# A change to a kernel

A Trainium2 kernel in Tile for eight cores. Each change is traced through the code before it is run; then its result is given, and at the end why.

## The inputs

From the reference program:

~~~python
kernel_name = 'mk_adaln_ffn_d1_seqx_r2_ff45a4'
~~~

The reference program's inputs, by name, type and shape, before any split over the cores:

~~~text
x: bfloat16 [32, 128, 2048]
cond_128: bfloat16 [32, 128]
fside_S_0: bfloat16 [128]
L0_cond_weight: bfloat16 [128, 32, 9]
L0_cond_c_weight: bfloat16 [128, 128]
L0_ffn_gate: bfloat16 [8, 16]
L0_ffn_kernel: bfloat16 [2048, 2048]
L0_ffn_bias: bfloat16 [2048]
L0_ffn_lora_A: bfloat16 [16, 32, 2048]
L0_ffn_lora_B: bfloat16 [16, 2048, 32]
L0_ffn_lora_A_shared: bfloat16 [32, 2048]
L0_ffn_lora_B_shared: bfloat16 [2048, 32]
~~~

## The kernel

This version passes the check below.

~~~python
from contextlib import ExitStack
from itertools import zip_longest
import ml_dtypes
import numpy as np
import concourse.bass as bass
import concourse.tile as tile
from concourse import mybir
from concourse.libnrt import PhysicalAddress, logical_to_physical_core_id
from concourse.masks import make_identity
from concourse.replica_groups import get_dma_mask_from_physical
BF16 = mybir.dt.bfloat16
F32 = mybir.dt.float32
ADD = mybir.AluOpType.add
MULT = mybir.AluOpType.mult
ENG = mybir.EngineType
GROUPS = [list(range(8))]
def input_shard_spec():
    every = ("core_a", "core_b", "hbm")
    return {
        "x": (every, None, None),
        "cond_128": (every, None),
        "L0_ffn_lora_A": (None, every, None),
        "L0_ffn_lora_B": (None, every, None),
        "L0_ffn_lora_A_shared": (every, None),
        "L0_ffn_lora_B_shared": (every, None),
    }
def _route(arm):
    rank = arm.logical % 8
    first = arm.logical - rank
    phys = [logical_to_physical_core_id(first + r, arm.node_id_4) for r in range(8)]
    pa = PhysicalAddress.from_phys(phys[0], node_id=arm.node_id_4)
    return rank, pa, [get_dma_mask_from_physical(p, phys[0]) for p in phys]
def kernel(tc, ins, outs):
    nc = tc.nc
    x = ins["x"]
    out = outs[0]
    NB, L, CB, PAD = 4, 2048, 4, 4
    diag = np.zeros((128, 24), np.float32)
    for p in range(128):
        diag[p, p % 8] = 1.0
        if p < 64:
            diag[p, 8 + p % 4] = 1.0
    for q in range(4):
        diag[64 + q, 12 + q] = 1.0
    for v in range(8):
        diag[96 + v, 16 + v] = 1.0
    diag_d = nc.inline_tensor(diag, name="lora_diag")
    spread = np.zeros((16, 256), np.float32)
    for a in range(16):
        spread[a, 8 * a : 8 * a + 8] = 1.0
        spread[a, 128 + 4 * a : 132 + 4 * a] = 1.0
    spread_d = nc.inline_tensor(spread.astype(ml_dtypes.bfloat16), name="lora_spread")
    with (
        ExitStack() as stack,
        tc.sbuf_pool(name="keep", bufs=1) as keep,
        tc.sbuf_pool(name="wpool", bufs=3) as wpool,
    ):
        x_pad = keep.tile([128, NB, PAD + L + 20], BF16, name="x_pad")
        x_nat = x_pad[:, :, PAD : PAD + L]
        hT = keep.tile([128, 16, NB * 128], BF16, name="hT")
        AT = keep.tile([128, 16, 2, 32], BF16, name="AT")
        AxZ = keep.tile([128, 128], BF16, name="AxZ")
        BT = keep.tile([128, L], BF16, name="BT")
        AxT = keep.tile([128, 2, 128], BF16, name="AxT")
        biasB = keep.tile([128, L], BF16, name="biasB")
        kern = ins["L0_ffn_kernel"][:, :].rearrange("(b B i) m -> b B i m", B=4, i=4)
        wt = [None] * CB
        def load_w(cb, eng, dst):
            loads = [
                eng.dma_start(out=dst[:, B], in_=kern[:, B, :, cb * 512 : (cb + 1) * 512]) for B in range(4)
            ]
            return loads[0]
        def new_w(cb):
            wt[cb] = wpool.tile([128, 4, 4, 512], BF16, name="wt")
        def prefetch_w(cb, after=None):
            new_w(cb)
            first = load_w(cb, nc.sync, wt[cb])
            if after is not None:
                tc.add_manual_dep(
                    first.ins, after.ins.name,
                    mybir.DependencyInfo(mybir.DependencyClass.Sync, mybir.DependencyReason.DATA),
                    reason="other transfers go first",
                )
        pmain = stack.enter_context(tc.psum_pool(name="pmain", bufs=4))
        ps1 = stack.enter_context(tc.psum_pool(name="ps1", bufs=4))
        def new_acc():
            return pmain.tile([128, 512], F32, name="pm")
        def main_mm(ps, cb, n, k0, k1, lo=0, hi=512, start=False, stop=False):
            mms = [
                nc.tensor.matmul(
                    ps[:, lo:hi],
                    lhsT=hT[:, kt, n * 128 : (n + 1) * 128],
                    rhs=wt[cb][:, kt // 4, kt % 4, lo:hi],
                    start=start and kt == k0,
                    stop=stop and kt == k1 - 1,
                )
                for kt in range(k0, k1)
            ]
            return mms[0]
        def low_rank(cb, accs, start, stop):
            for ps, n, lo, hi in accs:
                rows = slice(64 * (n % 2), 64 * (n % 2) + 64)
                nc.tensor.matmul(
                    ps[:, lo:hi],
                    lhsT=AxT[rows, n // 2, :],
                    rhs=BT[rows, cb * 512 + lo : cb * 512 + hi],
                    start=start,
                    stop=stop,
                )
        def add_bias(cb, n):
            cols = slice(cb * 512, (cb + 1) * 512)
            nc.vector.tensor_tensor(out=x_nat[:, n, cols], in0=x_nat[:, n, cols], in1=biasB[:, cols], op=ADD)
        def add_x(ps, cb, n, lo=0, hi=512):
            xs = x_nat[:, n, cb * 512 + lo : cb * 512 + hi]
            nc.vector.tensor_tensor(out=xs, in0=ps[:, lo:hi], in1=xs, op=ADD)
        ready = [None] * (CB + 1)
        def prepare(cb):
            if cb == CB:
                return
            accs = []
            for i, (_, n, lo, hi) in enumerate([p for p in pieces if p[0] == cb]):
                ps = ps1.tile([128, 512], F32, name="ps") if cb != 2 and i < 4 else new_acc()
                accs.append((ps, n, lo, hi))
            even = [a for a in accs if a[1] % 2 == 0]
            odd = [a for a in accs if a[1] % 2 == 1]
            order = [a for pair in zip_longest(odd, even) for a in pair if a is not None]
            low_rank(cb, order, True, False)
            ready[cb] = accs
        LAST = CB - 1, NB - 1
        cuts = {(CB - 1, 1): [0, 256, 512], (CB - 1, 2): [0, 256, 512], LAST: [0, 256]}
        pieces = []
        for cb in range(CB):
            for n in range(NB):
                at = cuts.get((cb, n), [0, 512])
                pieces += [(cb, n, lo, hi) for lo, hi in zip(at, at[1:])]
        stage = keep.tile([128, 2, 128], BF16, name="stage")
        x_stage = keep.tile([128, 2, 128], BF16, name="x_stage")
        def prepare_stage():
            add_bias(*LAST)
            for j in range(2):
                for h in range(2):
                    at = LAST[0] * 512 + 256 + 128 * h
                    nc.gpsimd.tensor_copy(
                        out=x_stage[64 * h : 64 * h + 64, j], in_=x_nat[64 * j : 64 * j + 64, LAST[1], at : at + 128]
                    )
        def compute_stage(j):
            cb, n = LAST
            ps = new_acc()
            tokens = slice(n * 128 + 64 * j, n * 128 + 64 * j + 64)
            for kt in range(-1, 16):
                for h in range(2):
                    lo = 256 + 128 * h
                    if kt < 0:
                        lhsT, rhs = AxZ[:, 64 * j : 64 * j + 64], BT[:, cb * 512 + lo : cb * 512 + lo + 128]
                    else:
                        lhsT, rhs = hT[:, kt, tokens], wt[cb][:, kt // 4, kt % 4, lo : lo + 128]
                    nc.tensor.matmul(
                        ps[64 * h : 64 * h + 64, 0:128], lhsT=lhsT, rhs=rhs, start=kt < 0, stop=kt == 15
                    )
            nc.vector.tensor_tensor(out=stage[:, j], in0=ps[:, 0:128], in1=x_stage[:, j], op=ADD)
        steps = []
        for p in pieces:
            cb, n, lo, hi = p
            mid = (lo + hi) // 2
            if cb == CB - 1 and hi - lo == 512:
                parts = [(cb, n, lo, mid, 0, 128), (cb, n, mid, hi, 0, 128)]
            elif (cb, n) == LAST:
                parts = [(*p, r, r + 32) for r in range(0, 128, 32)]
            elif cb == CB - 1 and n == NB - 2 and lo:
                parts = [(*p, 0, 64), (*p, 64, 128)]
            else:
                parts = [(*p, 0, 128)]
            for q in parts:
                rows = [q[4], q[5]] if q[5] - q[4] != 64 else [q[4], q[4] + 32, q[5]]
                stores = [(*q[:4], p0, p1) for p0, p1 in zip(rows, rows[1:])]
                steps.append(([(q, None)], [(q[2], q[3], 0, 128, None)] if q[4] == 0 else [], stores))
        cb, n = LAST
        for j, rows in enumerate(([0, 64], [64, 96, 128])):
            own = [(256 + 128 * h, 384 + 128 * h, 64 * j, 64 * j + 64, stage[64 * h : 64 * h + 64, j]) for h in range(2)]
            for p0, p1 in zip(rows, rows[1:]):
                at = p0 - 64 * j
                sends = [
                    ((cb, n, 256 + 128 * h, 384 + 128 * h, p0, p1), stage[64 * h + at : 64 * h + at + p1 - p0, j])
                    for h in range(2)
                ]
                steps.append((sends, own, [(cb, n, 256, 512, r, r + 32) for r in range(p0, p1, 32)]))
                own = []
        ov = out[:, :, :].rearrange("(r n) o m -> n o r m", n=NB)
        def deliver(cc, sems, lands, part, late):
            def landing(cb, n):
                return land[cb % (CB - 1)], n
            for arm in tc.SwitchCoreId([ENG.Pool, ENG.SP, ENG.Activation], n=256):
                rank, pa, masks = _route(arm)
                if rank == 0:
                    cc.wait_entry_barrier(synchronizes=lands)
                    each = sum(m.bit_count() for m in masks[1:])
                turn = 0
                for u, (sends, own, stores) in enumerate(part):
                    if rank != 0:
                        for (cb, n, lo, hi, p0, p1), src in sends:
                            spot, t = landing(cb, n)
                            if src is None:
                                src = x_nat[p0:p1, n, cb * 512 + lo : cb * 512 + hi]
                            cc.remote_dma(
                                spot[p0:p1, t, rank - 1, lo:hi],
                                src,
                                remote_sem=sems[u],
                                pid=pa.pnc,
                                routing_id=pa.rid,
                                dma_engine_mask=masks[rank],
                            )
                        continue
                    cb, n = stores[0][:2]
                    for lo, hi, p0, p1, src in own:
                        cols = slice(cb * 512 + lo, cb * 512 + hi)
                        nc.gpsimd.dma_start(
                            out=ov[n][p0:p1, 0, cols], in_=x_nat[p0:p1, n, cols] if src is None else src
                        )
                    got = []
                    for (cb, n, lo, hi, p0, p1), _ in sends:
                        spot, t = landing(cb, n)
                        got.append(spot[p0:p1, t, :, lo:hi])
                    cc.wait_inc(sems[u], each * len(sends), acquire=got)
                    for cb, n, lo, hi, p0, p1 in stores:
                        turn += 1
                        store = nc.gpsimd if not late else (nc.scalar if turn % 2 else nc.sync)
                        spot, t = landing(cb, n)
                        store.dma_start(
                            out=ov[n][p0:p1, 1:8, cb * 512 + lo : cb * 512 + hi], in_=spot[p0:p1, t, :, lo:hi]
                        )
        def compute(cb):
            if cb == 1:
                prefetch_w(3)
            for i, (ps, n, lo, hi) in enumerate(ready[cb]):
                if lo == 0 and (cb, n) != LAST:
                    add_bias(cb, n)
                last = i == len(ready[cb]) - 1
                half = 8 if last else 16
                main_mm(ps, cb, n, 0, half, lo, hi, stop=half == 16)
                if last:
                    prepare(cb + 1)
                    main_mm(ps, cb, n, half, 16, lo, hi, stop=True)
                add_x(ps, cb, n, lo, hi)
        with (
            tc.sbuf_pool(name="p1", bufs=1) as p1,
            ExitStack() as open_here,
        ):
            open_here.enter_context(
                tc.manual_schedule(engines={ENG.PE, ENG.Activation, ENG.DVE, ENG.SP, ENG.Pool})
            )
            XS = 1056
            w_sb = p1.tile([128, 32, 9], BF16, name="w_sb")
            nc.sync.dma_start(out=w_sb[:], in_=ins["L0_cond_weight"][:, :, :])
            nc.scalar.dma_start(out=x_nat[:, 0, 0:XS], in_=x[0, :, 0:XS])
            nc.sync.dma_start(out=x_nat[:, 0, XS:], in_=x[0, :, XS:])
            cw_sb = p1.tile([128, 128], BF16, name="cw_sb")
            nc.gpsimd.dma_start(out=cw_sb[:], in_=ins["L0_cond_c_weight"][:, :])
            condT = p1.tile([128, NB], BF16, name="condT")
            nc.scalar.dma_start(out=condT[:], in_=ins["cond_128"][:, :].rearrange("n d -> d n"))
            dummy = p1.tile([128, 512], BF16, name="dummy")
            nc.vector.memset(dummy[:], 0.0)
            warm = p1.tile([1, 8], F32, name="warm")
            nc.vector.memset(warm[:], 0.0)
            nc.scalar.copy(out=warm[:], in_=warm[:])
            ident = keep.tile([128, 128], BF16, name="ident")
            make_identity(nc, ident[:])
            nc.vector.memset(AxZ[0:64, :], 0.0)
            nc.vector.memset(x_pad[:, :, 0:PAD], 0.0)
            nc.vector.memset(x_pad[:, :, PAD + L :], 0.0)
            nc.sync.dma_start(out=x_nat[:, 1, :], in_=x[1, :, :])
            fside = p1.tile([128, 128], BF16, name="fside")
            nc.sync.dma_start(
                out=fside[:], in_=ins["fside_S_0"][:].rearrange("(u o) -> u o", u=1).broadcast_to([128, 128])
            )
            prefetch_w(0)
            g16 = p1.tile([128, 8], BF16, name="g16")
            nc.gpsimd.memset(g16[:], 0.0)
            nc.sync.dma_start(out=g16[0:16, :], in_=ins["L0_ffn_gate"][:, :].rearrange("b a -> a b"))
            spr = p1.tile([128, 256], BF16, name="spr")
            nc.gpsimd.memset(spr[:], 0.0)
            nc.sync.dma_start(out=spr[0:16, :], in_=spread_d[:, :])
            dg = p1.tile([128, 24], F32, name="dg")
            nc.sync.dma_start(out=dg[:], in_=diag_d[:, :])
            ga = p1.tile([128, 44], BF16, name="ga")
            ra = p1.tile([68, L], BF16, name="ra")
            raK = p1.tile([128, 16, 128], BF16, name="raK")
            nc.gpsimd.memset(raK[64:128], 0.0)
            nc.sync.dma_start(out=ra[0:64, :], in_=ins["L0_ffn_lora_A"][:, :, :].rearrange("a r l -> (a r) l"))
            nc.sync.dma_start(out=ra[64:68, :], in_=ins["L0_ffn_lora_A_shared"][:, :])
            nc.sync.dma_start(
                out=raK[96:104, 0:8, :],
                in_=ins["L0_ffn_lora_B_shared"][:, :].rearrange("(v k w) r -> v k (w r)", v=8, k=8),
            )
            rb = p1.tile([128, 1024], BF16, name="rb")
            nc.sync.dma_start(
                out=rb[:], in_=ins["L0_ffn_lora_B"][:, :, :].rearrange("a (v w) r -> (a v) (w r)", v=8)
            )
            nc.sync.dma_start(out=x_nat[:, 2, :], in_=x[2, :, :])
            nc.sync.dma_start(out=x_nat[:, 3, :], in_=x[3, :, :])
            nc.sync.dma_start(
                out=biasB[:],
                in_=ins["L0_ffn_bias"][:].rearrange("(u o) -> u o", u=1).broadcast_to([128, L]),
            )
            pd = ps1.tile([128, 512], F32, name="ps")
            def warm_up(times):
                for _ in range(times):
                    nc.tensor.matmul(pd[:], lhsT=dummy[:, 0:128], rhs=dummy[:], start=True, stop=True)
            warm_up(6)
            psw = ps1.tile([128, 9, 32], F32, name="ps")
            for k in range(9):
                for g in range(4):
                    rows = slice(32 * g, 32 * g + 32)
                    nc.tensor.matmul(
                        psw[rows, 8 - k, :], lhsT=w_sb[:, :, k], rhs=ident[:, rows], start=True, stop=True
                    )
            wg = p1.tile([128, 9, 32], BF16, name="wg")
            nc.scalar.copy(out=wg[:], in_=psw[:])
            pcw = ps1.tile([128, 128], F32, name="ps")
            nc.tensor.matmul(pcw[:], lhsT=cw_sb[:], rhs=ident[:], start=True, stop=True)
            cwT = p1.tile([128, 128], BF16, name="cwT")
            nc.scalar.copy(out=cwT[:], in_=pcw[:])
            warm_up(1)
            pcb = ps1.tile([128, NB, 128], F32, name="ps")
            for n in range(NB):
                nc.tensor.matmul(
                    pcb[:, n, :], lhsT=condT[:, n : n + 1].broadcast_to([128, 128]), rhs=cwT[:],
                    start=True, stop=True,
                )
            cb_sb = p1.tile([128, NB, 128], F32, name="cb_sb")
            nc.vector.tensor_tensor(
                out=cb_sb[:], in0=pcb[:],
                in1=fside[:].rearrange("p (u o) -> p u o", u=1).broadcast_to([128, NB, 128]), op=ADD,
            )
            offsets = [4, 13] + [m for m in range(-4, 20) if m not in (4, 13)]
            conv_sb = p1.tile([128, 512], F32, name="conv_sb")
            def conv_mm(n, accs):
                for m in offsets:
                    i0, i1 = max(0, m - 4), min(15, m + 4)
                    at = PAD + m
                    for g in range(4):
                        rows = slice(32 * g, 32 * g + 32)
                        nc.tensor.matmul(
                            accs[g][:, 32 * i0 : 32 * (i1 + 1)],
                            lhsT=x_pad[rows, n, at : at + L].rearrange("p (b j) -> p b j", j=16)[:, :, 0],
                            rhs=wg[rows, i0 - m + 4 : i1 - m + 5, :],
                            start=m == offsets[0],
                            stop=m == offsets[-1],
                        )
            def conv_add(n, accs):
                for g in range(4):
                    add, acc = nc.vector, accs[g]
                    if g == 0 and n in (0, 2):
                        add, acc = nc.gpsimd, conv_sb
                        if n == 0:
                            nc.scalar.copy(out=conv_sb[:], in_=accs[g][:])
                    add.tensor_tensor(
                        out=hT[:, :, n * 128 + 32 * g : n * 128 + 32 * g + 32],
                        in0=acc[:].rearrange("p (k o) -> p k o", o=32),
                        in1=cb_sb[:, n : n + 1, 32 * g : 32 * g + 32].broadcast_to([128, 16, 32]),
                        op=ADD,
                    )
            def conv(n, accs):
                conv_mm(n, accs)
                conv_add(n, accs)
            def conv_acc():
                return ps1.tile([128, 512], F32, name="ps")
            conv(0, [new_acc() for _ in range(4)])
            conv(1, [conv_acc() for _ in range(4)])
            nc.gpsimd.tensor_copy(out=ga[:, 32:44], in_=dg[:, 12:24])
            acc = [None] * NB
            acc[0] = new_acc()
            main_mm(acc[0], 0, 0, 0, 16, start=True)
            acc[1] = new_acc()
            main_mm(acc[1], 0, 1, 0, 2, start=True)
            pg = new_acc()[:, 0:16].rearrange("p (h b) -> p h b", h=2)
            for h in range(2):
                nc.tensor.matmul(
                    pg[:, h], lhsT=spr[:, 128 * h : 128 * h + 128], rhs=g16[:], start=True, stop=True
                )
            gb = p1.tile([128, 8, 8], BF16, name="gb")
            for h, (g, w) in enumerate(((gb[:], 8), (ga[:, 0:32].rearrange("p (b q) -> p b q", q=4), 4))):
                nc.vector.tensor_tensor(
                    out=g,
                    in0=pg[:, h].rearrange("p (b u) -> p b u", u=1).broadcast_to([128, 8, w]),
                    in1=dg[:, 8 * h : 8 * h + w].rearrange("p (u v) -> p u v", u=1).broadcast_to([128, 8, w]),
                    op=MULT,
                )
            raS = ra[:].rearrange("p (b k) -> p k b", k=16)
            nc.vector.tensor_copy(out=raK[0:68, 0:10], in_=raS[:, 0:10])
            nc.scalar.copy(out=raK[0:68, 10:16], in_=raS[:, 10:16])
            main_mm(acc[1], 0, 1, 2, 8)
            a2a_in = p1.tile([128, 2, 8, 128], BF16, name="a2a_in")
            a2a_out = p1.tile([128, 2, 8, 128], BF16, name="a2a_out")
            inA = a2a_in[:, 0].rearrange("p b (k t q) -> p k b t q", t=2, q=4)
            inB = a2a_in[:, 1].rearrange("p b (t v k) -> p k b t v", t=2, v=8)
            for h in range(2):
                cols = 36 if h else 44
                pla = (conv_acc() if h else new_acc())[:, 0 : 8 * cols].rearrange("p (k b) -> p k b", k=8)
                for k in range(8):
                    nc.tensor.matmul(
                        pla[:, k], lhsT=raK[:, 8 * h + k, :], rhs=ga[:, 0:cols], start=True, stop=True
                    )
                here = slice(8 * h, 8 * h + 8)
                nc.vector.tensor_copy(
                    out=inA[:, here, :, 0], in_=pla[:, :, 0:32].rearrange("p k (b q) -> p k b q", q=4)
                )
                def every(cols):
                    w = cols.stop - cols.start
                    return pla[:, :, cols].rearrange("p k (u v) -> p k u v", u=1).broadcast_to([128, 8, 8, w])
                nc.vector.tensor_copy(out=inA[:, here, :, 1], in_=every(slice(32, 36)))
                if h == 0:
                    sharedB = every(slice(36, 44))
            plb = conv_acc()[:].rearrange("p (k b v) -> p k b v", k=8, b=8)
            for k in range(8):
                nc.tensor.matmul(plb[:, k], lhsT=rb[:, 128 * k : 128 * k + 128], rhs=gb[:], start=True, stop=True)
            nc.scalar.copy(out=inB[:, :, :, 0], in_=plb)
            nc.scalar.copy(out=inB[:, :, :, 1], in_=sharedB)
            with tc.collective(replica_groups=GROUPS, shared_outs=[a2a_out[:]], sems=1) as cc:
                inc = cc.remote_dma_broadcast_einops(
                    a2a_out[:], a2a_in[:], remote_sem=cc.sems[0], rearrange="R P h S F -> S P h R F"
                )
                cc.wait_inc(cc.sems[0], inc, acquire=[a2a_out[:]])
            main_mm(acc[1], 0, 1, 8, 12)
            accs = [conv_acc() for _ in range(4)]
            conv_mm(2, accs)
            first_mm = main_mm(acc[1], 0, 1, 12, 16)
            for cb in (1, 2):
                prefetch_w(cb, first_mm)
            for h in range(2):
                nc.scalar.copy(
                    out=AT[:, 8 * h : 8 * h + 8].rearrange("p k t (s q) -> p s (k t) q", s=8),
                    in_=a2a_out[:, 0, :, 64 * h : 64 * h + 64].rearrange("p s (k q) -> p s k q", q=4),
                )
                if h == 0:
                    nc.scalar.copy(out=conv_sb[:], in_=accs[0][:])
            puts = [nc.gpsimd] + [nc.scalar] * 5 + [nc.gpsimd] * 2
            def place(i):
                put = puts[i]
                t, w = i // 4, i % 4
                (put.copy if put is nc.scalar else put.tensor_copy)(
                    out=BT[32 * t : 32 * t + 32, :].rearrange("r (s f w) -> r w s f", s=8, w=4)[:, w],
                    in_=a2a_out[32 * w : 32 * w + 32, 1, :, 64 * t : 64 * t + 64],
                )
            for i in range(4):
                place(i)
                if i == 0:
                    conv_add(2, accs)
            Ax = keep.tile([128, NB, 64], BF16, name="Ax")
            def ax_mm(n0):
                pax = ps1.tile([128, 2, 64], F32, name="ps")
                for n in range(2):
                    for kt in range(16):
                        nc.tensor.matmul(
                            pax[:, n, :], lhsT=hT[:, kt, (n0 + n) * 128 : (n0 + n + 1) * 128], rhs=AT[:, kt],
                            start=kt == 0, stop=kt == 15,
                        )
                nc.scalar.copy(out=Ax[:, n0 : n0 + 2], in_=pax[:])
            def ax_t(n0):
                paT = ps1.tile([128, 128], F32, name="ps")
                nc.tensor.matmul(
                    paT[:], lhsT=Ax[:, n0 : n0 + 2, :].rearrange("p n r -> p (n r)"), rhs=ident[:],
                    start=True, stop=True,
                )
                nc.scalar.copy(out=AxT[:, n0 // 2, :], in_=paT[:])
                if n0 == 2:
                    nc.scalar.copy(out=AxZ[64:128, :], in_=paT[64:128, :])
            ax_mm(0)
            for i in range(4, 8):
                place(i)
            acc[2] = new_acc()
            main_mm(acc[2], 0, 2, 0, 6, start=True)
            conv(3, [conv_acc() for _ in range(4)])
            nc.vector.tensor_copy(out=BT[64:128, :], in_=BT[0:64, :])
            for n in range(4):
                add_bias(0, n)
            prepare_stage()
            main_mm(acc[2], 0, 2, 6, 14)
            ax_t(0)
            main_mm(acc[2], 0, 2, 14, 16)
        with tc.sbuf_pool(name="landp", bufs=1) as landp:
            land = [landp.tile([128, NB, 7, 512], BF16, name=f"land{i}") for i in range(CB - 1)]
            early, late = steps[: 2 * NB], steps[2 * NB :]
            with tc.manual_schedule(engines={ENG.PE, ENG.DVE, ENG.SP, ENG.Pool, ENG.Activation}):
                lands = [land[0][:], land[1][:]]
                with tc.collective(replica_groups=GROUPS, shared_outs=lands, sems=len(early)) as cc:
                    ax_mm(2)
                    acc[3] = new_acc()
                    main_mm(acc[3], 0, 3, 0, 6, start=True)
                    ax_t(2)
                    main_mm(acc[3], 0, 3, 6, 8)
                    low_rank(0, [(acc[n], n, 0, 512) for n in range(3)], False, True)
                    low_rank(0, [(acc[3], 3, 0, 512)], False, False)
                    prepare(1)
                    for n in range(3):
                        add_x(acc[n], 0, n)
                    main_mm(acc[3], 0, 3, 8, 16, stop=True)
                    add_x(acc[3], 0, 3)
                    compute(1)
                    deliver(cc, cc.sems, lands, early, False)
                lands = [land[2][:], land[0][:]]
                with tc.collective(
                    replica_groups=GROUPS, shared_outs=lands, sems=len(late), stream="late"
                ) as cc:
                    compute(2)
                    compute(3)
                    for j in range(2):
                        compute_stage(j)
                    deliver(cc, cc.sems, lands, late, True)
~~~

## The check

Each version is built for the chip and then run in the instruction-level simulator with its race detector on. The run must end, and the outputs must be finite and agree with the reference within bounds. A version can fail by a data race, a semaphore race, a deadlock, NaN or inf, wrong values, a read of memory that it has not written, or a refusal by the build. The simulator fills memory that was never written with NaN and refuses most reads of bytes that still belong to an earlier tile. Tile gives a tile its slot at its first write; tiles of one tag take their slots in the order in which the code first writes them, while other ready work may be reordered; a deadlock over slots is found when the kernel is built. The race detector takes semaphore waits and drains, with what follows from them, as order. Queue order serves between TensorE's matmuls and transposes, except in the row-tile case below; on another engine it does not order a compute instruction's write after an earlier compute instruction's read, whatever the distance. It also counts as data races, when nothing orders them, two engines on one PSUM bank and 32-partition quadrant, reads included; two matmuls from different row tiles of one tiling mode into one bank and quadrant; and two Pool instructions in which different Q7 cores both read or both write the same 16 partitions, the cores being counted from each operand's start partition. A wait on an engine's compute instruction covers its earlier compute instructions. Most reads of SBUF or PSUM bytes last written under another tensor's name are refused, padding included.

## Change 1, to the kernel above

~~~diff
--- before.py
+++ after.py
@@ -114,20 +114,25 @@
             xs = x_nat[:, n, cb * 512 + lo : cb * 512 + hi]
             nc.vector.tensor_tensor(out=xs, in0=ps[:, lo:hi], in1=xs, op=ADD)
         ready = [None] * (CB + 1)
-        def prepare(cb):
-            if cb == CB:
-                return
-            accs = []
-            for i, (_, n, lo, hi) in enumerate([p for p in pieces if p[0] == cb]):
-                ps = ps1.tile([128, 512], F32, name="ps") if cb != 2 and i < 4 else new_acc()
-                accs.append((ps, n, lo, hi))
-            even = [a for a in accs if a[1] % 2 == 0]
-            odd = [a for a in accs if a[1] % 2 == 1]
-            order = [a for pair in zip_longest(odd, even) for a in pair if a is not None]
-            low_rank(cb, order, True, False)
-            ready[cb] = accs
+        def prepare(*cbs):
+            order = []
+            for cb in cbs:
+                here = pieces if cb < CB else []
+                ready[cb] = []
+                for c, n, lo, hi in here:
+                    if c == cb:
+                        ps = None
+                        if (c, n) != LAST:
+                            ps = new_acc() if cb == CB - 2 else ps1.tile([128, 512], F32, name="ps")
+                            order.append((cb, (ps, n, lo, hi)))
+                        ready[cb].append((ps, n, lo, hi))
+            even = [a for a in order if a[1][1] % 2 == 0]
+            odd = [a for a in order if a[1][1] % 2 == 1]
+            for pair in zip_longest(odd, even):
+                for cb, a in filter(None, pair):
+                    low_rank(cb, [a], True, False)
         LAST = CB - 1, NB - 1
-        cuts = {(CB - 1, 1): [0, 256, 512], (CB - 1, 2): [0, 256, 512], LAST: [0, 256]}
+        cuts = {(CB - 1, 2): [0, 256, 512], LAST: [0, 256]}
         pieces = []
         for cb in range(CB):
             for n in range(NB):
@@ -231,15 +236,16 @@
         def compute(cb):
             if cb == 1:
                 prefetch_w(3)
-            for i, (ps, n, lo, hi) in enumerate(ready[cb]):
+            for ps, n, lo, hi in ready[cb]:
+                if ps is None:
+                    ps = new_acc()
+                    nc.tensor.matmul(
+                        ps[:, lo:hi], lhsT=AxZ[:], rhs=BT[:, cb * 512 + lo : cb * 512 + hi],
+                        start=True, stop=False,
+                    )
                 if lo == 0 and (cb, n) != LAST:
                     add_bias(cb, n)
-                last = i == len(ready[cb]) - 1
-                half = 8 if last else 16
-                main_mm(ps, cb, n, 0, half, lo, hi, stop=half == 16)
-                if last:
-                    prepare(cb + 1)
-                    main_mm(ps, cb, n, half, 16, lo, hi, stop=True)
+                main_mm(ps, cb, n, 0, 16, lo, hi, stop=True)
                 add_x(ps, cb, n, lo, hi)
         with (
             tc.sbuf_pool(name="p1", bufs=1) as p1,
@@ -496,6 +502,7 @@
                     main_mm(acc[3], 0, 3, 8, 16, stop=True)
                     add_x(acc[3], 0, 3)
                     compute(1)
+                    prepare(2, 3)
                     deliver(cc, cc.sems, lands, early, False)
                 lands = [land[2][:], land[0][:]]
                 with tc.collective(
~~~

### Trace

1. The hunks, in order.
   - `prepare` becomes `prepare(*cbs)`. It builds one list over several column blocks, with tags `ps` (pool `ps1`, 4 banks) and `pm` (pool `pmain`, 4 banks). `LAST` gets `None` instead of a tile.
   - `cuts` loses `(CB - 1, 1)`, so block 3, n=1 is one piece [0,512].
   - `compute` no longer splits the last piece in two halves or calls `prepare(cb + 1)`. For a `None` entry it takes `new_acc()` and seeds it with an `AxZ`/`BT` matmul.
   - `prepare(2, 3)` is added after `compute(1)`, inside the early collective.

2. The new `prepare`, by hand. For `prepare(1)`, pieces with c=1 are n=0..3, each [0,512]. None is `LAST` = (3,3), and cb is not 2, so four `ps1` tiles are taken. odd = n1, n3 and even = n0, n2, so the order is n1, n0, n3, n2. The old code gave the same tags and order. `filter(None, pair)` drops only the padding `None`, since entries are non-empty tuples. Rebinding `cb` in the last loop happens after `ready[cb]` is filled, and `pieces` and `LAST` exist before the first call, so names resolve.

3. `prepare(2, 3)`. Block 2 gives four `new_acc()`. Block 3 pieces are (0,0,512), (1,0,512), (2,0,256), (2,256,512) and (3,0,256). The last is `LAST` and gets `None`, so four `ps1` tiles remain. odd = (2,1),(2,3),(3,1) and even = (2,0),(2,2),(3,0),(3,2a),(3,2b). Writes come in the order (2,1),(2,0),(2,3),(2,2),(3,1),(3,0),(3,2a),(3,2b): eight tiles in eight banks.

4. Can these eight first writes block for ever? The `pmain` slots hold `acc[0]`..`acc[3]`. Their last readers are `add_x(acc[n], 0, n)` for n=0..2 and `add_x(acc[3], 0, 3)`, both coded before `compute(1)`. The `ps1` slots hold `ready[1]`, whose last reads are the `add_x` calls of `compute(1)`, also coded earlier. Those DVE reads wait only for earlier matmuls, `add_bias` and data. PE therefore waits on DVE work that never waits on a later PE instruction. No cycle arises.

5. `LAST` in `compute(3)` is the fifth `pm` tile since block 2. At that point blocks 2's four tiles have all had `add_x` in `compute(2)`, so a slot frees. The two `compute_stage` tiles follow as sixth and seventh, on slots freed the same way. Nothing takes a `ps` slot after `prepare(2, 3)`, so holding all four through `compute(2)` starves nobody.

6. Do row tiles collide? `low_rank` uses K=64 at rows 0 or 64, by n parity. Each of the eight banks receives exactly one such matmul, then full K=128 ones. Neighbours such as (2,1) at row 64 and (2,0) at row 0 go to different banks. When a bank is reused, for example (3,1) at row 64 in a slot that held a block 1 tile, the old tile's matmuls were followed by the DVE `add_x`, and the slot release waits on that read. The race over one bank and quadrant needs two unordered row tiles of one mode, and here the waits separate them. For the full-array matmuls after the seed, the Trainium skill's tensor-engine page says matmuls start and complete in program order.

7. The seed for `LAST`: is it the right product? Old code used rows 64:128 of `AxT[:, 1]` and `BT`, since n=3. `AxZ[64:128, :]` is copied from `paT[64:128, :]` in `ax_t(2)`, the same source as `AxT[64:128, 1]`. `nc.vector.memset(AxZ[0:64, :], 0.0)` fills the rest, and `BT[0:64]` is written by `place`, finite, so the upper half adds 0. Shapes: lhsT [128,128], rhs [128,256], output `ps[:, 0:256]`, fp32 in one bank. `AxZ` is written in `ax_t(2)`, well before `compute(3)`, and Tile tracks the read of that name. The operand is legal for TensorE.

8. Accumulation flags. The seed has `start=True`; `main_mm(..., 0, 16, ..., stop=True)` leaves `start` false for every kt. The PSUM page says the first matmul clears the bank's bits and the rest add where the bit is set. For each of the eight prepared tiles, `low_rank(cb, [a], True, False)` is the only start, one group per bank. Could holding block 3's partial sums through `compute(2)` lose them? Block 2 works in `pm` banks only, so no other start touches the `ps` banks.

9. Removed calls. `compute(1)` used to call `prepare(2)` and `compute(2)` to call `prepare(3)`; both are covered by `prepare(2, 3)`. `compute(3)` called `prepare(4)`, which returned at once. `ready[2]` and `ready[3]` are filled before use. Splitting kt 0..8 and 8..16 becomes one pass over 0..16, the same sum.

10. Bias. For (3,1) the piece has lo=0, so `add_bias` runs once on all 512 columns. (3,2) gets it at lo=0 only. `LAST` is skipped, `prepare_stage` having added it. The compute order then adds `ps[:, 0:512]` to `x_nat` once.

11. Does the cut change alter the transfers? Formerly (3,1) gave two pieces of 256, each one step. Now `hi - lo == 512` splits it into (0,256) and (256,512), rows 0..128, also two steps with equal sends, `own` and stores. Steps for late: block 2 has 4, then 2 + 2 + 3 + 4 + 3, so 18 as before; early stays 8. `sems=len(late)` and `each * len(sends)` keep their values. The sends of both halves now depend on one `add_x` of 512 columns, a wider dependency, still tracked on the bytes of `x_nat`.

12. `prepare(2, 3)` inside the early collective adds only PE matmuls reading `AxT` and `BT`, both complete earlier under their own names. PSUM tiles living across the collective boundary belong to `pmain` and `ps1`, opened on the outer stack. `deliver` has no PE work, so its neighbours on PE are the last `main_mm` of block 1 and the first of block 2.

13. Weighing. No step left a fault open. The riskiest new access is the seeding of four `ps` banks early, with block 1's tiles just read; the `add_x(ps, cb, n, lo, hi)` calls coded before `prepare(2, 3)` close it. The `AxZ` seed is closed by the memset and the copy from `paT`. The forecast is that the version passes.

Verdict before the run: it passes the check (chance of passing: 90 in 100).

### Result

The version passed the check.

## Why change 1 passed

A near version deadlocked:

~~~text
concourse.bass_interp.DeadlockException: Deadlock detected!
Tile ps_972 (needed by I-980, InstMatmult from kernel.py::103) is waiting for a slot of tag 'ps' (without tag= or offset=, a tile's tag is its name) of pool 'ps1' (bufs=4); all of that tag's slots are held by ps_880, ps_969, ps_970, ps_971.
If the tiles on a line above must be live at the same time, raise bufs= for their tag or give some of them another tag.
Core 0, ins I-981, InstMatmult from kernel.py::90 deadlocked waiting for instruction I-980, InstMatmult from kernel.py::103 to start in instruction I-981
[cut]
~~~

From that version to this one:

~~~diff
--- before.py
+++ after.py
@@ -237,5 +237,5 @@
             if cb == 1:
                 prefetch_w(3)
-            for i, (ps, n, lo, hi) in enumerate(ready[cb]):
+            for ps, n, lo, hi in ready[cb]:
                 if ps is None:
                     ps = new_acc()
@@ -246,10 +246,5 @@
                 if lo == 0 and (cb, n) != LAST:
                     add_bias(cb, n)
-                last = i == len(ready[cb]) - 1 and cb == 1
-                half = 8 if last else 16
-                main_mm(ps, cb, n, 0, half, lo, hi, stop=half == 16)
-                if last:
-                    prepare(2, 3)
-                    main_mm(ps, cb, n, half, 16, lo, hi, stop=True)
+                main_mm(ps, cb, n, 0, 16, lo, hi, stop=True)
                 add_x(ps, cb, n, lo, hi)
         with (
@@ -508,4 +503,5 @@
                     add_x(acc[3], 0, 3)
                     compute(1)
+                    prepare(2, 3)
                     deliver(cc, cc.sems, lands, early, False)
                 lands = [land[2][:], land[0][:]]
~~~

Tightest place: `prepare(2, 3)` takes four `ps` tiles at once, for block 3's pieces n=0, n=1 and both halves of n=2. Pool `ps1` has `bufs=4`, and block 1's four tiles held all of it. Every block 1 tile must therefore have the matmuls that its last read waits for coded before the fourth of these first writes on the tensor queue.

The line that keeps this is `prepare(2, 3)` placed after `compute(1)`. All four `add_x(ps, cb, n, lo, hi)` reads then depend only on matmuls already ahead of it.

The near version called it inside the last piece, between `main_mm(ps, cb, n, 0, half, lo, hi, stop=half == 16)` and `main_mm(ps, cb, n, half, 16, lo, hi, stop=True)`. Three slots were free and went to `ps_969`, `ps_970`, `ps_971`. The fourth was still `ps_880`, block 1's n=3 tile: it is the only `ps` tile there whose last matmuls and `add_x` come after the call. `ps_972`'s seed I-980 waited for it, while I-981, the `main_mm` matmul next behind I-980 and so the first of the second half, waited for I-980.

In the starting kernel the same mid-piece call was safe: `cb != 2` sent block 2 to `pmain`, and block 3 took `ps` only after block 1 had finished.

The rule (a slot frees after its tile's last reader) comes from the message and the code's order.

The trace in hindsight. Step 4 decided it: the `ps1` slots hold `ready[1]`, whose reads are coded ahead of `prepare(2, 3)`, so the tensor queue waits only on work that needs no later matmul. Step 5 closes the companion `pm` count. Recounted: eight first writes in the order given in step 3, four `ps` tiles, 8 early and 18 late steps. The pass settles the slot order at the build, and the `AxZ` seed and the accumulation in the simulator; a chip was not run. No step rested on left-out lines.

To carry over. When a change allocates several tiles of one tag ahead of use in a `tc.manual_schedule` region that orders the writing engine, count the free slots at that point on the queue: a tile whose last read depends on a later instruction of the same in-order queue still counts as held.
